# Two message-passing passes, layer normalisation, and a weighted graph convolution

A Trainium2 kernel in raw Bass, and a series of changes to it. Each change is traced through the code, then its result is given.

The first two passes run 101 groups of 1024 edges: the tensor engine forms pre-activations in PSUM banks 0 to 3, the vector engine adds the gathered rows, the scalar engine applies the ReLU, and the tensor engine sums messages per 64-node window into bank 4 or 5 by slot. The vector engine adds each window into `aggT` and raises `agg_added`, and `sums` waits for that count before it reuses a slot. Each batch also selects table rows into `ps_own` in bank 6, which the scalar engine copies to `own_rows`, and the second pass counts degrees with `degree_products`. The third pass applies the weighted convolution. All order between engines comes from explicit semaphores, and `flag`, set by two span tests that the check's edge lists meet, makes every engine take its `If` branch.

## The inputs

The reference program's inputs, by name, type and shape:

~~~text
x: float32 [3125, 128]
src: int32 [103125]
dst: int32 [103125]
edge_attr_32: float32 [103125, 32]
edge_weight: float32 [103125]
L0_gnn_We1: float32 [288, 128]
L0_gnn_be1: float32 [128]
L0_gnn_We2: float32 [128, 128]
L0_gnn_be2: float32 [128]
L0_gnn_bias: float32 [128]
L1_gnn_weight: float32 [128, 128]
L1_gnn_bias: float32 [128]
~~~

## The kernel

This version passes the check below. Parts that the changes do not touch are left out, as marked.

~~~python
import concourse.bass as bass
from concourse import mybir
from contextlib import ExitStack
P = 128
NODES = 3125
EDGES = 103125
CE = 32
TILES = 26
NPAD = TILES * P
CH = 8
HALF = CH // 2
GE = CH * P
NG = -(-EDGES // GE)
PAIRS = (NG - 1) // 2
W = 64
CW = 8
HI = -(-NODES // P)
MID = HI * P // 2
BATCHES = (NG - 5) // 4
OWN_AT = CH - 1
DEG_AT = 4 * BATCHES - 2
PARTS4 = [(0, 6), (6, 6), (12, 6), (18, 7)]
KEYS = HI * CW
NWIN = -(-NODES // W)
OFF = 8191
BLK = 2 * P
NBLK = NPAD // BLK
EPS = 1e-5
TURN = "EPPEPEP" * 2
SIZE = {"E": 2, "P": 1}
def groups_in(items):
    return sum(SIZE[kind] for kind in items)
TG = groups_in(TURN)
TURNS = NG // TG
E_TURN, P_TURN = TURN.count("E"), TURN.count("P")
E_LAST = E_TURN * TURNS
P_LAST = P_TURN * TURNS
E_LAG, P_LAG = 3, 2
QUADS = [(q, min(4, TILES - q)) for q in range(0, TILES, 4)]
PIECES = [(t, min(7, TILES - t)) for t in range(0, TILES, 7)]
OUT_ACT = [t for t in range(1, 20, 2)]
OUT_DVE = [t for t in range(TILES) if t not in OUT_ACT]
OUTS = [(0, 1), (1, 1), (2, 2)] + QUADS[1:]
FULL = NODES // P
REST = NODES - FULL * P
def build(nc, xT, src_g, src_em, src_row, dst_row, dst_em, w_em, eaT, We1, be1, We2, be2, bias0, W1T, bias1,
          out, p_dram, q_dram, z_dram, base_dram, span_dram, cbase_dram):
    f32, bf16, f16, i32 = mybir.dt.float32, mybir.dt.bfloat16, mybir.dt.float16, mybir.dt.int32
    ALU, ACT, AX = mybir.AluOpType, mybir.ActivationFunctionType, mybir.AxisListType
    ctx = ExitStack()
    with ctx:
        def sb(name, shape, dt=f32):
            return ctx.enter_context(nc.sbuf_tensor(name, shape, dt))
        def sem(name):
            return ctx.enter_context(nc.semaphore(name))
# ... lines 56 to 158 left out
        ps = ctx.enter_context(nc.psum_tensor("ps", [P, 8, 512], f32))
        def hot_bf(s):
            return hot[s][:, :, 1, :].bitcast(bf16)[:, :, 0:W]
        def ps_pre(s, h):
            return ps[:, 2 * s + h, :]
        def ps_agg(s):
            return ps[:, 4 + s, 0:W]
        def ps_cw(s):
            return ps[0:4, 4 + s, W:2 * W]
        ps_own = ps[:, 6, :]
        ps_deg = ps[:, 7, 0:TILES]
        ps_ids = ps[:, 7, :].bitcast(f16)[:, 0:4 * P]
        const_in = sem("const_in")
        meta_in = sem("meta_in")
        grp_in = sem("grp_in")
        x_in = [sem(f"x_in{i}") for i in range(len(PIECES))]
        xs_in = sem("xs_in")
        wpq_in = sem("wpq_in")
        be1_in = sem("be1_in")
        base_out = sem("base_out")
# ... lines 179 to 272 left out
        def again(p, g):
            return p > 0 or type(g) is not int or g >= 2
        def nth(p, g):
            return p * NG + g
        def is_own(g):
            return type(g) is not int or 3 <= g < NG - 2
        def gathered(g):
            return CH - 1 if is_own(g) or g == NG - 1 else CH
        USES = [PAIRS + 1, PAIRS]
        TAILS = [3 * USES[0] + 2, 3 * USES[1] + 2]
        def rows_of(p, s, h, g, k):
            if h == 0:
                return 16 * HALF * used(p, s, k)
            wide = 1 if type(g) is int and g in (0, 1) else 2 if s == 0 or (type(g) is int and g == NG - 2) else 1
            return k * 48 + 16 * (p * TAILS[s] + wide)
        def rows_of3(h, i, at, back=0):
            n = i * (P_TURN // 2) + TURN[:at].count("P") // 2 + 1 - back
            return n * (16 * HALF) + rows_before3(TURN[:at].count("P") % 2, h)
        def rows_before3(slot, h):
            return 2 * (16 * HALF * USES[slot] if h == 0 else 16 * TAILS[slot])
        def groups(eng, step):
            step(0, 0, 1, 1, 0)
            step(1, 1, 1, 2, 0)
            step(2, 0, 2, 3, 0)
            def four(q):
                step(q * 4 - 1, 1, q * 2, 0, q)
                step(q * 4, 0, q * 2 + 1, 1, q)
                step(q * 4 + 1, 1, q * 2 + 1, 2, q)
                step(q * 4 + 2, 0, q * 2 + 2, 3, q)
            with eng.Fori(1, BATCHES - 1) as q:
                four(q)
            four(BATCHES - 1)
            for g in range(4 * BATCHES - 1, NG):
                step(g, g % 2, g // 2 + 1, 0, None)
        def batch(p, q):
            return p * BATCHES + q
        def used(p, s, k):
            return p * (PAIRS + (1 if s == 0 else 0)) + k
        def turns(eng, step):
            def turn(i):
                for at, kind in enumerate(TURN):
                    step(i, at, i * TG + groups_in(TURN[:at]),
                         i * TURN.count(kind) + TURN[:at].count(kind))
# ... lines 316 to 318 left out
        def early(i, at):
            n = TURN[:at].count(TURN[at])
            return type(i) is int and i == 0 and n < (E_LAG if TURN[at] == "E" else P_LAG)
        def adds(i, at):
            if type(i) is int and i == 0:
                return sum(SIZE[TURN[a]] for a in range(at + 1) if not early(0, a))
            return i * TG + (groups_in(TURN[:at + 1]) - 2 * E_LAG - P_LAG)
        def place(kind, n):
            return [a for a, k in enumerate(TURN) if k == kind][n]
        def used3(i, at):
            r = TURN[:at].count("P")
            return 2 * (PAIRS + (1 if r % 2 == 0 else 0)) + i * (P_TURN // 2) + r // 2 + 1
        LAST_USE = 2 * (PAIRS + 1) + P_LAST // 2 + 1
        @block.sync
        def _(sp):
            sp.dma_start(dgrp, dst_row.rearrange("(g c p) -> g c p", c=CH, p=P)).then_inc(grp_in, 16)
            sp.dma_start(wpq[:, :, :], We1[0:2 * P, :].rearrange("(a f) n -> f a n", a=2)).then_inc(wpq_in, 16)
            for i in range(0, len(PIECES), 2):
                cols = slice(PIECES[i][0] * P, min(sum(PIECES[i]) * P, NODES))
                sp.dma_start(hT[:, cols], xT[:, cols]).then_inc(x_in[i], 16)
            sp.dma_start(be1_bc[:, :], be1.rearrange("(a n) -> a n", a=1).to_broadcast([P, P])).then_inc(be1_in, 16)
            sp.dma_start(dsts[:, :], dst_em).then_inc(meta_in, 16)
            sp.dma_start(ws[:, :], w_em).then_inc(meta_in, 16)
            sp.dma_start(srcs, src_em).then_inc(meta_in, 16)
            sp.dma_start(bias0_col[:, :], bias0.rearrange("(n a) -> n a", a=1)).then_inc(const_in, 16)
            for s in range(2):
                sp.dma_start(rhs[s][W:W + CE, :], We1[2 * P:2 * P + CE, :]).then_inc(rhs_const[s], 16)
            sp.wait_ge(dve_const, 2)
            sp.dma_start(be2_row[0:1, :], be2.rearrange("(a n) -> a n", a=1)).then_inc(const_in, 16)
            sp.dma_start(we2[:, :], We2).then_inc(const_in, 16)
            sp.dma_start(w1t[:, :], W1T).then_inc(const_in, 16)
            sp.dma_start(bias1_bc[:, :], bias1.rearrange("(a n) -> a n", a=1).to_broadcast([P, P])
                         ).then_inc(const_in, 16)
            sp.wait_ge(flag_ready, 1)
            fast = sp.value_load(flag[0:1, 0:1], min_val=0, max_val=1)
            for p in range(3):
                if p < 2:
                    sp.wait_ge(p_copied, 13 * (p + 1))
                    for s in range(2):
                        sp.dma_start(idx[s][:, :], src_g[s, :, :]).then_inc(idx_in[s], 16)
                    for q, (t0, n) in enumerate(QUADS):
                        sp.wait_ge(q_copied, 13 * p + (t0 + n) // 2)
                        sp.dma_start(q_dram.rearrange("(t p) f -> p t f", p=P)[:, t0:t0 + n, :],
                                     node_b[:, t0:t0 + n, :]).then_inc(q_out, 16)
                else:
                    for q, (t0, n) in enumerate(QUADS):
                        sp.wait_ge(z_even, (t0 + n) // 2)
                        sp.wait_ge(z_odd, (t0 + n) // 2)
                        sp.dma_start(z_dram.rearrange("(t p) f -> p t f", p=P)[:, t0:t0 + n, :],
                                     node_b[:, t0:t0 + n, :]).then_inc(z_out, 16)
                with sp.If(fast == 1):
                    def load(g, s, k, j, q):
                        first = type(g) is int and g < 2
                        old = p > 0 or not first
                        if old:
                            sp.wait_ge(oht_made, nth(p, g) - 1)
                        row = dst_row[bass.ds(g * GE, GE)].rearrange("(a n) -> a n", a=1)
                        sp.dma_start(dbc[s][:, :], row.to_broadcast([W, GE])).then_inc(dbc_in[s], 16)
                        if old:
                            if first:
                                sp.wait_ge(rows_in[s][1], 16 * p * TAILS[s])
                            else:
                                sp.wait_ge(rows_in[s][1], rows_of(p, s, 1, g - 2, k - 1))
                        if not first:
                            sp.dma_start(idx[s][:, :], src_g[bass.ds(g, 1), :, :].rearrange("a p k -> (a p) k")
                                         ).then_inc(idx_in[s], 16)
                        if old:
                            sp.wait_ge(pre_mm, 2 * (nth(p, g) - 1))
                        sp.dma_start(lhs[s][W:W + CE, :], eaT[:, bass.ds(g * GE, GE)]).then_inc(ea_in[s], 16)
                        if type(g) is int and g == 0:
                            sp.wait_ge(q_out, 16 * len(QUADS) * (p + 1))
                        sp.sem_inc(passed, 1)
                        b = sp.value_load(base_row[0:1, bass.ds(g, 1)], min_val=0, max_val=NODES - 1)
                        sp.dma_start(rhs[s][0:W, :], q_dram[bass.ds(b, W), :]).then_inc(qw_in[s], 16)
# ... lines 393 to 430 left out
        def _(pool):
            pool.iota(iota_row[:, :], pattern=[[1, W]], base=0, channel_multiplier=0,
                      allow_small_or_imprecise_dtypes=True).then_inc(pool_const, 1)
            pool.iota(iota_col[:, :], pattern=[[0, 1]], base=0, channel_multiplier=1,
                      allow_small_or_imprecise_dtypes=True).then_inc(pool_const, 1)
            pool.memset(ident[:, :], 0.0).then_inc(pool_const, 1)
            pool.iota(lane[:, :], pattern=[[0, 1]], base=0, channel_multiplier=1).then_inc(pool_const, 1)
            pool.iota(iota_key[:, :], pattern=[[1, KEYS]], base=0, channel_multiplier=0,
                      allow_small_or_imprecise_dtypes=True).then_inc(pool_const, 1)
            pool.iota(iota_lo[:, :], pattern=[[1, P]], base=0, channel_multiplier=0,
                      allow_small_or_imprecise_dtypes=True).then_inc(pool_const, 1)
            pool.iota(row_id[:, :], pattern=[[P, HI]], base=-MID, channel_multiplier=1,
                      allow_small_or_imprecise_dtypes=True).then_inc(pool_const, 1)
            pool.memset(cw[:, :], 0.0).then_inc(pool_const, 1)
            pool.memset(aggT[:, :], 0.0).then_inc(pool_const, 1)
            pool.wait_ge(pool_const, 9)
            pool.affine_select(out=ident[:, :], in_=ident[:, :], compare_op=ALU.not_equal, fill=1.0,
                               base=0, pattern=[[-1, P]], channel_multiplier=1).then_inc(pool_const, 1)
            pool.wait_ge(bounds, 10)
            pool.dma_start(base_dram.rearrange("(n a) -> n a", a=1), bint[:, :]).then_inc(base_out, 16)
            pool.dma_start(span_dram.rearrange("(n a) -> n a", a=2), spans[:, :]).then_inc(base_out, 16)
            pool.dma_start(cbase_dram.rearrange("(n a) -> n a", a=CH), cint[:, :]).then_inc(base_out, 16)
            pool.wait_ge(base_out, 48)
            brow = base_dram.rearrange("(a n) -> a n", a=1)
            pool.dma_start(span_row[:, :], span_dram.rearrange("(a n) -> a n", a=1)).then_inc(base_in, 16)
            pool.dma_start(base_row[:, :], brow).then_inc(base_in, 16)
            pool.dma_start(base_bc[:, :], brow.to_broadcast([P, NG])).then_inc(base_in, 16)
            pool.dma_start(cbase, cbase_dram.rearrange("(a n) -> a n", a=1).to_broadcast([P, NG * CH])
                           ).then_inc(base_in, 16)
            pool.wait_ge(flag_ready, 1)
            fast = pool.value_load(flag[0:1, 0:1], min_val=0, max_val=1)
            def rows(out_, table, index):
                return pool.indirect_dma_start(out=out_, out_offset=None, in_=table,
                                               in_offset=bass.IndirectOffsetOnAxis(ap=index, axis=0))
            for p in range(3):
                table = p_dram if p < 2 else z_dram
                if p < 2:
                    pool.wait_ge(p_out, 16 * len(QUADS) * (p + 1))
# ... lines 469 to 487 left out
                    def step3(i, at, g, n):
                        if TURN[at] == "P":
                            gather3(TURN[:at].count("P") % 2, used3(i, at),
                                    None if type(i) is int and n < 2 else n - 1)
# ... lines 492 to 511 left out
        def _(pe):
            pe.wait_ge(wpq_in, 16)
            pe.wait_ge(dve_const, 1)
            def pre_products(s, h, own=False):
                for c in range(h * HALF, (h + 1) * HALF):
                    open_ = own and c == OWN_AT
                    last = nc.tensor.matmul(ps_pre(s, h)[:, (c % HALF) * P:(c % HALF + 1) * P],
                                            lhs[s][:, c * P:(c + 1) * P], rhs[s][:, :], start=True, stop=not open_)
                return last
            def tally_products(s):
                for c in range(CH):
                    nc.tensor.matmul(ps_cw(s), tally[s][:, c, :], hot_bf(s)[:, c, :],
                                     start=(c == 0), stop=(c == CH - 1))
            def sum_products(p, s, c0, c1):
                for c in range(c0, c1):
                    last = nc.tensor.matmul(ps_agg(s), (msg if p < 2 else gat)[s][:, c, :],
                                            hot[s][:, c, (0 if p < 2 else 1), :], start=(c == 0), stop=(c == CH - 1))
                return last
            def scatter_products(p, s):
                if p == 0:
                    tally_products(s)
                return sum_products(p, s, 0, CH)
            for p in range(3):
# ... lines 535 to 551 left out
                if p == 0:
                    pe.wait_ge(flag_ready, 1)
                    fast = pe.value_load(flag[0:1, 0:1], min_val=0, max_val=1)
                    pe.wait_ge(const_in, 16 * 5)
                    pe.wait_ge(pool_const, 10)
                    pe.wait_ge(dve_const, 8)
                    for s in range(2):
                        pe.wait_ge(rhs_const[s], 16)
                def degree_products():
                    for t in range(TILES):
                        mm = nc.tensor.matmul(ps_deg[:, t:t + 1], cw[:, t * P:(t + 1) * P], parts[:, 0:1],
                                              start=True, stop=True)
                    mm.then_inc(deg_mm, 1)
                with pe.If(fast == 1):
                    def turn_ids(q):
                        for i in range(4):
                            col = own_ids[:, bass.ds(q * 4 + 3 + i, 1)].to_broadcast([P, P])
                            tr = nc.tensor.transpose(ps_ids[:, i * P:(i + 1) * P], col, ident16[:, :])
                        tr.then_inc(ids_turned, 1)
                    def own_part(j, q):
                        done = batch(p, q) * 4 + j
                        pe.wait_ge(shot_made, done + 1)
                        if j == 3 and not (type(q) is int and q == BATCHES - 1):
                            turn_ids(q + 1)
                        if j == 0:
                            if not (p == 0 and type(q) is int and q == 0):
                                pe.wait_ge(own_copied, batch(p, q))
                            if type(q) is int and q == 0:
                                pe.wait_ge(part_left, 2 * len(QUADS) * (p + 1))
                                pe.wait_ge(part_cut, 2 * len(QUADS) * (p + 1))
                        t0, n = PARTS4[j]
                        for t in range(t0, t0 + n):
                            for k in range(3):
                                mm = nc.tensor.matmul(ps_own, p_part[k][:, t, :],
                                                      shot[j % 2][:, t - t0, :, :].rearrange("p j e -> p (j e)"),
                                                      start=(t == 0 and k == 0), stop=(t == HI - 1 and k == 2))
                        mm.then_inc(own_mm, 1)
                    def products(g, s, k, j, q):
                        n = nth(p, g)
                        pe.wait_ge(oht_made, n + 1)
                        pe.wait_ge(ea_in[s], 16 * used(p, s, k))
                        pe.wait_ge(qw_in[s], 16 * used(p, s, k))
                        for h in range(2):
                            if again(p, g):
                                pe.wait_ge(pre_added, 2 * (n - 2) + h + 1)
                            last = pre_products(s, h, own=is_own(g))
                            if h == 1 and is_own(g):
                                pe.wait_ge(own_copied, batch(p, q))
                                last = nc.tensor.matmul(ps_pre(s, 1)[:, (OWN_AT % HALF) * P:], own_rows[:, j, :],
                                                        ident[:, :], start=False, stop=True)
                            last.then_inc(pre_mm, 1)
                    def sums(g, s):
                        n = nth(p, g)
                        if again(p, g):
                            pe.wait_ge(agg_added, n - 1)
                        if p == 0:
                            pe.wait_ge(hotw_made, g + 1)
                            tally_products(s)
                        else:
                            pe.wait_ge(hot_made, n + 1)
                        pe.wait_ge(relu_done, 2 * n + 1)
                        sum_products(p, s, 0, HALF)
                        pe.wait_ge(relu_done, 2 * n + 2)
                        sum_products(p, s, HALF, CH).then_inc(scat_mm, 1)
                    def step(g, s, k, j, q):
                        if q is not None:
                            own_part(j, q)
                        if type(g) is not int:
                            products(g + 1, 1 - s, k + s, (j + 1) % 4, q + 1 if j == 3 else q)
                        elif g < NG - 1:
                            products(g + 1, 1 - s, k + s, (g + 2) % 4, (g + 2) // 4)
                        sums(g, s)
                        if p == 1 and type(g) is int and g == DEG_AT:
                            degree_products()
                    def adjacency(q, m, first):
                        n = q * 2 + m
                        for b in range(CH // 2):
                            if b % 2 == 0:
                                pe.wait_ge(ehot_made, 2 * n + b // 2 + 1)
                            if not (first and m == 0):
                                pe.wait_ge(adj_copied, (n - 1) * (CH // 2) + b + 1)
# ... lines 633 to 644 left out
                    def merge_sums(q, slot, added):
                        pe.wait_ge(part_copied, q + 1)
                        pe.wait_ge(mrg_made, q + 1)
                        if added is not None:
                            pe.wait_ge(sums_added, added)
                        nc.tensor.matmul(ps[:, 7, 0:2 * W], part[:, :], mrg[slot][:, :], start=True, stop=True
                                         ).then_inc(merge_mm, 1)
                    def scatter3(m, slot, i, at, added):
                        for h in range(2):
                            pe.wait_ge(rows_in[slot][h], rows_of3(h, i, at) if at is not None else
                                       rows_before3(slot, h) + 16 * HALF * (P_LAST // 2 + 1))
                        pe.wait_ge(photw_made, m + 1)
                        if added is not None:
                            pe.wait_ge(sums_added, added)
                        scatter_products(2, slot).then_inc(pscat_mm, 1)
# ... lines 660 to 665 left out
                        adjacency(n, 0, start and r == 0)
                        if not (start and r < 2):
                            merge_sums(n - 2, (r + 1) % 3, None if start and r == 2 else adds(i, at))
                        if not (start and r < 1):
                            block_sums(n - 1, (r + 1) % 2, start and r == 1)
                        adjacency(n, 1, False)
                    if p < 2:
                        if p == 0:
                            pe.wait_ge(ids_kept, 2)
                        turn_ids(0)
                        products(0, 0, 1, 1, 0)
                        own_part(0, 0)
                        groups(pe, step)
                    else:
                        turns(pe, step3)
                        done = TG * TURNS - 2 * E_LAG - P_LAG
                        merge_sums(E_LAST - 2, (E_LAST - 2) % 3, done + 2)
                        block_sums(E_LAST - 1, 1, False)
                        merge_sums(E_LAST - 1, (E_LAST - 1) % 3, done + 6)
                        scatter3(P_LAST, 0, None, None, done + 3)
                with pe.Else():
                    if p == 1:
                        degree_products()
                    with pe.Fori(0, NG) as g:
                        n = nth(p, g)
                        if p < 2:
                            pe.wait_ge(g_lhs, n + 1)
                            pe.wait_ge(g_ea, 16 * (n + 1))
                            pe.wait_ge(g_qw, 16 * (n + 1))
                            for h in range(2):
                                last = pre_products(0, h)
                            last.then_inc(g_pre, 1)
# ... lines 698 to 704 left out
                def counted(b):
                    if b >= 4:
                        pe.wait_ge(cb_added, b - 3)
                    nc.tensor.matmul(ps[:, b % 4, 0:BLK], be2_row[:, :], cw[:, b * BLK:(b + 1) * BLK],
                                     start=True, stop=True).then_inc(cb_mm, 1)
                def updated(b):
                    nc.tensor.matmul(ps[:, 4 + b % 4, 0:BLK], we2[:, :], aggT[:, b * BLK:(b + 1) * BLK],
                                     start=True, stop=True).then_inc(m_mm, 1)
                if p == 0:
                    pe.wait_ge(agg_clear, 1)
# ... lines 715 to 719 left out
                if p == 1:
                    pe.wait_ge(agg_clear, 3)
                    pe.wait_ge(dchain, 1)
                    for b in range(NBLK + 2):
                        if b < NBLK:
# ... lines 725 to 758 left out
        def _(act):
# ... lines 760 to 762 left out
            def split_weight(k):
                nc.scalar.copy(w_part[k], ws[:, :] if k == 0 else w_left).then_inc(w_split, 1)
                act.wait_ge(w_split, 2 * k + 1)
                nc.scalar.copy(wp[:, k, :], w_part[k]).then_inc(w_kept, 1)
            for p in range(3):
                if p < 2:
# ... lines 769 to 783 left out
                    if p == 0:
                        act.wait_ge(meta_in, 48)
                        for k in range(3):
                            if k:
                                act.wait_ge(w_split, 2 * k)
                            split_weight(k)
                    def degree_roots():
                        act.wait_ge(dchain, 3)
                        nc.scalar.activation(dtmp[:, :], dtmp[:, :], ACT.Sqrt).then_inc(ln_std, 1)
                    with act.If(fast == 1):
                        def one_hots(g, s, k):
                            n = nth(p, g)
                            act.wait_ge(dbc_in[s], 16 * used(p, s, k))
                            if again(p, g):
                                act.wait_ge(pre_mm, 2 * (n - 1))
                            nc.scalar.activation(lhs[s][0:W, :], dbc[s][:, :], ACT.Abs,
                                                 bias=base_p[0:W, bass.ds(g, 1)], scale=-1.0).then_inc(away_made, 1)
                            act.wait_ge(away_made, n + 1)
                            nc.scalar.activation(lhs[s][0:W, :], lhs[s][0:W, :], ACT.Relu, bias=1.0, scale=-1.0
                                                 ).then_inc(oht_made, 1)
                        def relu(g, s, k, j, q):
                            if type(g) is not int or g < NG - 1:
                                one_hots(g + 1, 1 - s, k + s)
                            if j == 3 and q is not None:
                                act.wait_ge(own_mm, batch(p, q) * 4 + 4)
                                nc.scalar.copy(own_rows[:, :, :], ps_own.rearrange("p (j e) -> p j e", e=P)
                                               ).then_inc(own_copied, 1)
                            n = nth(p, g)
                            added = gathered(g)
# ... lines 813 to 816 left out
                            if added < CH:
                                nc.scalar.activation(msg[s][:, added, :], ps_pre(s, 1)[:, (added % HALF) * P:], ACT.Relu)
                            m = msg[s][:, HALF:added, :]
                            nc.scalar.activation(m, m, ACT.Relu).then_inc(relu_done, 1)
                            if p == 1 and type(g) is int and g == DEG_AT + 2:
                                degree_roots()
                        for q, (t0, n) in enumerate(QUADS):
                            n = min(n, HI - t0)
                            nc.scalar.copy(p_part[0][:, t0:t0 + n, :], node_a[:, t0:t0 + n, :]).then_inc(part_cut, 1)
                        if p == 0:
                            act.wait_ge(rel_ready, 2)
                        one_hots(0, 0, 1)
                        for q, (t0, n) in enumerate(QUADS):
                            n = min(n, HI - t0)
                            act.wait_ge(part_left, 2 * len(QUADS) * p + q + 1)
                            nc.scalar.copy(p_part[1][:, t0:t0 + n, :], rest[:, t0:t0 + n, :]).then_inc(part_cut, 1)
                        groups(act, relu)
                    with act.Else():
                        if p == 1:
                            degree_roots()
                        with act.Fori(0, NG) as g:
                            act.wait_ge(g_add, 2 * nth(p, g) + 2)
                            nc.scalar.activation(msg[0][:, :, :], msg[0][:, :, :], ACT.Relu).then_inc(g_relu, 1)
                if p == 1:
                    act.wait_ge(p_out, 2 * 16 * len(QUADS))
                    for q, (t0, n) in enumerate(QUADS):
                        act.wait_ge(u_tr, q + 1)
                        nc.scalar.copy(node_a[:, t0:t0 + n, :],
                                       ps[:, q % 4, 0:n * P].rearrange("p (t f) -> p t f", f=P)).then_inc(u_copied, 1)
                    act.wait_ge(ln_var, TILES)
                    nc.scalar.activation(std[:, :], mv[:, :, 1], ACT.Sqrt, bias=eps[:, 0:1]).then_inc(ln_std, 1)
# ... lines 848 to 852 left out
                    for q, (t0, n) in enumerate(QUADS):
                        act.wait_ge(z_tr, q + 1)
                        nc.scalar.copy(aggT[:, t0 * P:(t0 + n) * P], ps[:, q % 4, 0:n * P]).then_inc(z_copied, 1)
            def twice_x():
                act.wait_ge(ln_scale, 4)
                for t in range(1, TILES, 2):
                    nc.scalar.activation(x1[:, t, :], node_a[:, t, :], ACT.Identity, bias=xshift[:, t:t + 1],
                                         scale=xscale[:, t:t + 1]).then_inc(x_odd, 1)
            with act.If(fast == 1):
# ... lines 862 to 870 left out
                def copy_sums(q, first):
                    act.wait_ge(part_mm, q + 1)
                    if not first:
                        act.wait_ge(merge_mm, q)
                    nc.scalar.copy(part[:, :], ps[:, 6, 0:P]).then_inc(part_copied, 1)
                def step3(i, at, g, n):
                    r = TURN[:at].count(TURN[at])
# ... lines 878 to 910 left out
        def _(dve):
            V = nc.vector
            V.memset(hT[:, NODES:NPAD], 0.0).then_inc(dve_const, 1)
            V.memset(be2_row[:, :], 0.0).then_inc(dve_const, 1)
            V.memset(parts[:, :], 1.0).then_inc(dve_const, 1)
            dve.wait_ge(dve_const, 3)
            V.memset(parts[0:1, :], 0.0).then_inc(dve_const, 1)
            V.memset(ones[:, :], 1.0).then_inc(dve_const, 1)
            V.memset(eps[:, :], EPS).then_inc(dve_const, 1)
            for s in range(2):
                V.memset(tally[s][:, :, :], 1.0).then_inc(dve_const, 1)
            for s in range(3):
                V.memset(mrg[s][:, :], 0.0).then_inc(mrg_clear, 1)
            dve.wait_ge(grp_in, 16)
            V.tensor_reduce(cmin[:, :], dgrp, AX.X, ALU.min).then_inc(bounds, 1)
            V.scalar_tensor_tensor(dreal, dgrp, float(NODES), dgrp, ALU.is_lt, ALU.mult
                                   ).then_inc(bounds, 1)
            dve.wait_ge(bounds, 2)
            V.tensor_reduce(cmax[:, :], dreal, AX.X, ALU.max).then_inc(bounds, 1)
            V.tensor_reduce(bmin[:, :], cmin[:, :], AX.X, ALU.min).then_inc(bounds, 1)
            V.tensor_copy(cint[:, :], cmin[:, :]).then_inc(bounds, 1)
            dve.wait_ge(bounds, 5)
            V.tensor_reduce(bmax[:, :], cmax[:, :], AX.X, ALU.max).then_inc(bounds, 1)
            V.tensor_tensor(cspan[:, :], cmax[:, :], cmin[:, :], ALU.subtract).then_inc(bounds, 1)
            V.tensor_copy(bint[:, :], bmin[:, :]).then_inc(bounds, 1)
            dve.wait_ge(bounds, 8)
            V.tensor_tensor(spans[:, 0:1], bmax[:, :], bmin[:, :], ALU.subtract).then_inc(bounds, 1)
            V.tensor_reduce(spans[:, 1:2], cspan[:, :], AX.X, ALU.max).then_inc(bounds, 1)
            def flags():
                dve.wait_ge(base_in, 64)
                V.tensor_reduce(span_max[:, :], span_row[:, :].rearrange("a (n k) -> a k n", k=2), AX.X, ALU.max
                                ).then_inc(bounds, 1)
                dve.wait_ge(bounds, 11)
                V.tensor_single_scalar(fits[:, 0:1], span_max[:, 0:1], float(W), ALU.is_lt).then_inc(bounds, 1)
                V.tensor_single_scalar(fits[:, 1:2], span_max[:, 1:2], float(CW), ALU.is_lt).then_inc(bounds, 1)
                dve.wait_ge(bounds, 13)
                V.tensor_tensor(flag[:, :], fits[:, 0:1], fits[:, 1:2], ALU.mult).then_inc(flag_ready, 1)
            def chunk_lanes():
                V.tensor_single_scalar(src_hi, srcs, 7, ALU.arith_shift_right).then_inc(chunk_ready, 1)
                V.tensor_single_scalar(srcs, srcs, P - 1, ALU.bitwise_and).then_inc(chunk_ready, 1)
                V.tensor_tensor(key[:, :], dsts[:, :], cbase, ALU.subtract).then_inc(chunk_ready, 1)
                V.tensor_scalar(lane_hi[:, :], lane[:, :], CH * CW - 1, CW.bit_length() - 1, ALU.bitwise_and,
                                ALU.arith_shift_right).then_inc(chunk_ready, 1)
# ... lines 954 to 960 left out
            def chunk_columns():
# ... lines 962 to 965 left out
                V.tensor_tensor(picked.rearrange("r (g c) -> r g c", c=CH), cbase.rearrange("r (g c) -> r g c", c=CH),
                                mine[:, :].unsqueeze(1).to_broadcast([P, NG, CH]), ALU.mult).then_inc(chunk_ready, 1)
                dve.wait_ge(chunk_ready, 11)
                V.tensor_reduce(mcol[:, :], picked.rearrange("r (g c) -> r g c", c=CH), AX.X, ALU.add
# ... lines 970 to 974 left out
            def one_hot(s, ids, window):
                return V.tensor_tensor(hot[s][:, :, 0, :], window[:, :].unsqueeze(1).to_broadcast([P, CH, W]),
                                       ids.unsqueeze(2).to_broadcast([P, CH, W]), ALU.is_equal)
            def tally_up(s, g):
                V.tensor_copy(tally[s][:, :, 1:4].rearrange("p c w -> p w c"), wp[:, :, bass.ds(g * CH, CH)])
                return V.tensor_copy(hot_bf(s), hot[s][:, :, 0, :])
            def weigh(s, g):
                return V.tensor_tensor(hot[s][:, :, 1, :], hot[s][:, :, 0, :],
                                       ws[:, bass.ds(g * CH, CH)].unsqueeze(2).to_broadcast([P, CH, W]), ALU.mult)
            def join():
# ... lines 985 to 988 left out
                dve.wait_ge(ln_std, 1)
                V.reciprocal(dtmp[:, :], dtmp[:, :]).then_inc(dchain, 1)
                dve.wait_ge(dchain, 4)
                V.tensor_tensor(dinv[:, :], dtmp[:, :], dmask[:, :], ALU.mult).then_inc(dchain, 1)
            def fast_steps(eng, scatter_hots, table_parts, vector_step, add_window, p):
                scatter_hots(0, 0)
# ... lines 995 to 999 left out
            def weight_left(k):
                dve.wait_ge(w_split, 2 * k + 1)
                V.tensor_tensor(w_left, ws[:, :] if k == 0 else w_left, w_part[k], ALU.subtract).then_inc(w_split, 1)
            def twice_x():
                dve.wait_ge(ln_scale, 4)
                for t in range(0, TILES, 2):
                    V.tensor_scalar(x1[:, t, :], node_a[:, t, :], mv[:, t, 0:1], xscale[:, t:t + 1],
                                    ALU.subtract, ALU.mult).then_inc(x_even, 1)
            dve.wait_ge(be1_in, 16)
            for p in range(3):
                if p < 2:
                    if p:
                        dve.wait_ge(q_out, 16 * len(QUADS))
                    for j in range(TILES // 2):
                        dve.wait_ge(q_mm, 13 * p + j + 1)
                        V.tensor_tensor(node_b[:, 2 * j:2 * j + 2, :],
                                        ps[:, 4 + j % 4, 0:2 * P].rearrange("p (t f) -> p t f", t=2),
                                        be1_bc[:, :].unsqueeze(1).to_broadcast([P, 2, P]), ALU.add
                                        ).then_inc(q_copied, 1)
                    if p == 0:
                        flags()
                        dve.wait_ge(flag_ready, 1)
                        fast = dve.value_load(flag[0:1, 0:1], min_val=0, max_val=1)
                        dve.wait_ge(pool_const, 10)
                        V.tensor_scalar(base_p[:, :], base_bc[:, :], iota_col[:, 0:1], None, ALU.add
                                        ).then_inc(rel_ready, 1)
                        dve.wait_ge(meta_in, 48)
                        V.tensor_tensor(drel[:, :].rearrange("p (g c) -> p g c", c=CH),
                                        dsts[:, :].rearrange("p (g c) -> p g c", c=CH),
                                        base_bc[:, :].unsqueeze(2).to_broadcast([P, NG, CH]), ALU.subtract
                                        ).then_inc(rel_ready, 1)
                    if p == 0:
                        V.tensor_scalar(own_ids[:, :].unsqueeze(2),
# ... lines 1033 to 1037 left out
                        dve.wait_ge(w_kept, 3)
                        dve.wait_ge(rel_ready, 2)
                        dve.wait_ge(dve_const, 8)
                        dve.wait_ge(const_in, 16 * 5)
                    else:
                        dve.wait_ge(agg_clear, 2)
                def degrees():
                    dve.wait_ge(deg_mm, 1)
                    V.tensor_scalar_add(deg[:, :], ps_deg, 1.0).then_inc(dchain, 1)
                    dve.wait_ge(dchain, 1)
                    V.tensor_single_scalar(dmask[:, :], deg[:, :], 0.0, ALU.is_gt).then_inc(dchain, 1)
                    dve.wait_ge(dchain, 2)
                    V.tensor_copy(dtmp[:, :], ones[:, 0:1].to_broadcast([P, TILES])).then_inc(bounds, 1)
                    dve.wait_ge(bounds, 14)
                    V.copy_predicated(dtmp[:, :], dmask[:, :].bitcast(mybir.dt.uint32), deg[:, :]
                                      ).then_inc(dchain, 1)
                with dve.If(fast == 1):
                    def add_window(g, s):
# ... lines 1056 to 1072 left out
                    def table_parts():
# ... lines 1074 to 1080 left out
                        for q, (t0, n) in enumerate(QUADS):
                            n = min(n, HI - t0)
                            dve.wait_ge(part_cut, base + len(QUADS) + q + 1)
                            V.tensor_tensor(p_part[2][:, t0:t0 + n, :], rest[:, t0:t0 + n, :],
                                            p_part[1][:, t0:t0 + n, :], ALU.subtract).then_inc(part_left, 1)
                        dve.wait_ge(part_left, base + 2 * len(QUADS))
                        dve.wait_ge(p_out, 16 * len(QUADS) * (p + 1))
                        own_hots(0, 0)
                        own_hots(1, 0)
                    def own_hots(j, q):
                        done = batch(p, q) * 4 + j
                        if j == 0:
                            dve.wait_ge(ids_turned, batch(p, q) + 1)
                        if not (p == 0 and type(q) is int and q == 0 and j < 2):
                            dve.wait_ge(own_mm, done - 1)
# ... lines 1096 to 1135 left out
                    def add_sums(kind, g, n, bank, before):
                        if before is None:
                            dve.wait_ge(z_copied, len(QUADS))
                        for m in range(SIZE[kind]):
# ... lines 1140 to 1142 left out
                            if before is not None or m > 0:
                                dve.wait_ge(sums_added, m if before is None else before + m)
                            a = aggT[:, bass.ds(b, W)]
                            V.tensor_tensor(a, a, ps[:, bank, m * W:(m + 1) * W], ALU.add).then_inc(sums_added, 1)
# ... lines 1147 to 1172 left out
                    def back(kind, r, at):
                        r -= E_LAG if kind == "E" else P_LAG
                        per = E_TURN if kind == "E" else P_TURN
                        here = groups_in(TURN[:at])
                        return here - groups_in(TURN[:place(kind, r % per)]) + (0 if r >= 0 else TG)
# ... lines 1178 to 1268 left out
                    def tile_stats(t):
                        dve.wait_ge(u_copied, t // 4 + 1)
                        V.bn_stats(stats[:, t, :], node_a[:, t, :]).then_inc(ln_stats, 1)
# ... lines 1272 to 1325 left out
def kernel(**inputs):
# ... lines 1327 to 1348 left out
    args = {n: nc.dram_tensor(n, a.shape, mybir.dt.from_np(a.dtype), kind="ExternalInput").ap()
            for n, a in arrays.items()}
    out = nc.dram_tensor("out", (NODES, P), f32, kind="ExternalOutput").ap()
    scratch = {n: nc.dram_tensor(n, (NPAD, P), f32, kind="Internal").ap() for n in ("p_dram", "q_dram", "z_dram")}
    build(nc, out=out, base_dram=nc.dram_tensor("base_dram", (NG,), i32, kind="Internal").ap(),
          cbase_dram=nc.dram_tensor("cbase_dram", (NG * CH,), i32, kind="Internal").ap(),
          span_dram=nc.dram_tensor("span_dram", (2 * NG,), f32, kind="Internal").ap(), **scratch, **args)
# ... lines 1356 to 1358 left out
~~~

## The check

Each version is built for the chip and then run in the instruction-level simulator with its race detector on. The run must end, and the outputs must be finite and agree with the reference within bounds. A version can fail by a data race (a PSUM bank conflict among them), a semaphore race, a deadlock, NaN or inf, wrong values, a read of memory that it has not written, or a refusal by the build. The simulator fills memory that was never written with NaN and refuses most reads of bytes that still belong to an earlier tile.

## Change 1, to the kernel above

~~~diff
--- before.py
+++ after.py
@@ -166,7 +166,7 @@
         def ps_cw(s):
             return ps[0:4, 4 + s, W:2 * W]
         ps_own = ps[:, 6, :]
-        ps_deg = ps[:, 7, 0:TILES]
+        ps_deg = ps[:, 4, P:P + TILES]
         ps_ids = ps[:, 7, :].bitcast(f16)[:, 0:4 * P]
         const_in = sem("const_in")
         meta_in = sem("meta_in")
@@ -343,12 +343,6 @@
             sp.dma_start(bias0_col[:, :], bias0.rearrange("(n a) -> n a", a=1)).then_inc(const_in, 16)
             for s in range(2):
                 sp.dma_start(rhs[s][W:W + CE, :], We1[2 * P:2 * P + CE, :]).then_inc(rhs_const[s], 16)
-            sp.wait_ge(dve_const, 2)
-            sp.dma_start(be2_row[0:1, :], be2.rearrange("(a n) -> a n", a=1)).then_inc(const_in, 16)
-            sp.dma_start(we2[:, :], We2).then_inc(const_in, 16)
-            sp.dma_start(w1t[:, :], W1T).then_inc(const_in, 16)
-            sp.dma_start(bias1_bc[:, :], bias1.rearrange("(a n) -> a n", a=1).to_broadcast([P, P])
-                         ).then_inc(const_in, 16)
             sp.wait_ge(flag_ready, 1)
             fast = sp.value_load(flag[0:1, 0:1], min_val=0, max_val=1)
             for p in range(3):
@@ -366,6 +360,12 @@
                         sp.wait_ge(z_odd, (t0 + n) // 2)
                         sp.dma_start(z_dram.rearrange("(t p) f -> p t f", p=P)[:, t0:t0 + n, :],
                                      node_b[:, t0:t0 + n, :]).then_inc(z_out, 16)
+                if p == 0:
+                    sp.dma_start(be2_row[0:1, :], be2.rearrange("(a n) -> a n", a=1)).then_inc(const_in, 16)
+                    sp.dma_start(we2[:, :], We2).then_inc(const_in, 16)
+                    sp.dma_start(w1t[:, :], W1T).then_inc(const_in, 16)
+                    sp.dma_start(bias1_bc[:, :], bias1.rearrange("(a n) -> a n", a=1).to_broadcast([P, P])
+                                 ).then_inc(const_in, 16)
                 with sp.If(fast == 1):
                     def load(g, s, k, j, q):
                         first = type(g) is int and g < 2
@@ -586,6 +586,13 @@
                                                       shot[j % 2][:, t - t0, :, :].rearrange("p j e -> p (j e)"),
                                                       start=(t == 0 and k == 0), stop=(t == HI - 1 and k == 2))
                         mm.then_inc(own_mm, 1)
+                    def keep_clock():
+                        pe.wait_ge(own_copied, batch(p, BATCHES))
+                        for t in range(6):
+                            for k in range(3):
+                                nc.tensor.matmul(ps_own, p_part[k][:, t, :],
+                                                 shot[0][:, t, :, :].rearrange("p j e -> p (j e)"),
+                                                 start=True, stop=True)
                     def products(g, s, k, j, q):
                         n = nth(p, g)
                         pe.wait_ge(oht_made, n + 1)
@@ -620,6 +627,8 @@
                             products(g + 1, 1 - s, k + s, (j + 1) % 4, q + 1 if j == 3 else q)
                         elif g < NG - 1:
                             products(g + 1, 1 - s, k + s, (g + 2) % 4, (g + 2) // 4)
+                        if q is None:
+                            keep_clock()
                         sums(g, s)
                         if p == 1 and type(g) is int and g == DEG_AT:
                             degree_products()
@@ -823,13 +832,15 @@
                         for q, (t0, n) in enumerate(QUADS):
                             n = min(n, HI - t0)
                             nc.scalar.copy(p_part[0][:, t0:t0 + n, :], node_a[:, t0:t0 + n, :]).then_inc(part_cut, 1)
-                        if p == 0:
-                            act.wait_ge(rel_ready, 2)
-                        one_hots(0, 0, 1)
+                        if p == 1:
+                            one_hots(0, 0, 1)
                         for q, (t0, n) in enumerate(QUADS):
                             n = min(n, HI - t0)
                             act.wait_ge(part_left, 2 * len(QUADS) * p + q + 1)
                             nc.scalar.copy(p_part[1][:, t0:t0 + n, :], rest[:, t0:t0 + n, :]).then_inc(part_cut, 1)
+                        if p == 0:
+                            act.wait_ge(rel_ready, 2)
+                            one_hots(0, 0, 1)
                         groups(act, relu)
                     with act.Else():
                         if p == 1:
~~~

The change moves `ps_deg` into bank 4 with `DEG_AT` unchanged, issues four constant loads after the first `q_dram` stores, adds `keep_clock` matmuls, and delays the first pass's `one_hots(0, 0, 1)`. Two things are to be checked: whether `keep_clock` overwrites `ps_own` only after its last copy, and whether `degree_products`, issued right after `sums` at `DEG_AT`, is ordered against the vector engine's read of `ps_agg(0)`.

Batches 0 to 23 each end in one scalar-engine copy of `ps_own` to `own_rows`, which raises `own_copied`: 24 per pass, the last at group 94. `keep_clock` runs at groups 95 to 100, where q is `None`, behind `pe.wait_ge(own_copied, batch(p, BATCHES))`, which is 24 and then 48. `products` for group 95 has already waited for the same count in step 94. The overwrite of `ps_own` follows its last copy.

`DEG_AT` is 94, in slot 0, so `sums(94, 0)` fills `ps_agg(0)` in bank 4 and its last matmul raises `scat_mm`. `degree_products` follows with no wait and writes columns 128 to 153 of that bank. The vector engine reads group 94's sums once they are complete, which can be while these 26 products run. That add is the 196th, and the tensor engine first asks for 196 in `sums(96, 0)`, where n is 197. The Trainium skill's PSUM page counts a matmul write against a vector read in one bank and quadrant as a collision even on disjoint columns. Nothing orders the two, so they race.

Verdict: it fails with a data race.

Result: the version failed with a data race.

~~~text
PsumBankConflict: PSUM bank conflict (core 0): DVE READ(ps) and the earlier PE WRITE(ps) both use PSUM bank 4, partitions 0-31, and nothing orders them: the earlier instruction is PE instruction #8181 and engine DVE is only synchronized with PE instructions through #8171. Two engines may not access one 2048-byte PSUM bank within the same 32-partition quadrant at the same time, reads included and whether or not their bytes overlap (here partitions 0-127 on PE and 0-127 on DVE): the bank is one single-ported RAM per partition and the hardware does not arbitrate. On trn2 the NEFF runs to completion and NRT reports TRAINIUM_NC_ERROR_TYPE_PSUM_COLLISION (NRT_EXEC_COMPLETED_WITH_ERR, code 1004), a colliding read can return corrupted data and a colliding Activation or DVE write is mostly dropped; measured for every pairing of a PE write, an Activation read or write and a DVE read or write in one block, clean across quadrants and across banks. Order the two with a semaphore wait, or put them on different banks. (neuron-cc's scheduler fences such pairs, in a pass concourse does not run; Tile serializes the accesses to each PSUM bank.)
[cut]
~~~

## Change 2, to the kernel above

~~~diff
--- before.py
+++ after.py
@@ -343,12 +343,6 @@
             sp.dma_start(bias0_col[:, :], bias0.rearrange("(n a) -> n a", a=1)).then_inc(const_in, 16)
             for s in range(2):
                 sp.dma_start(rhs[s][W:W + CE, :], We1[2 * P:2 * P + CE, :]).then_inc(rhs_const[s], 16)
-            sp.wait_ge(dve_const, 2)
-            sp.dma_start(be2_row[0:1, :], be2.rearrange("(a n) -> a n", a=1)).then_inc(const_in, 16)
-            sp.dma_start(we2[:, :], We2).then_inc(const_in, 16)
-            sp.dma_start(w1t[:, :], W1T).then_inc(const_in, 16)
-            sp.dma_start(bias1_bc[:, :], bias1.rearrange("(a n) -> a n", a=1).to_broadcast([P, P])
-                         ).then_inc(const_in, 16)
             sp.wait_ge(flag_ready, 1)
             fast = sp.value_load(flag[0:1, 0:1], min_val=0, max_val=1)
             for p in range(3):
@@ -366,6 +360,12 @@
                         sp.wait_ge(z_odd, (t0 + n) // 2)
                         sp.dma_start(z_dram.rearrange("(t p) f -> p t f", p=P)[:, t0:t0 + n, :],
                                      node_b[:, t0:t0 + n, :]).then_inc(z_out, 16)
+                if p == 0:
+                    sp.dma_start(be2_row[0:1, :], be2.rearrange("(a n) -> a n", a=1)).then_inc(const_in, 16)
+                    sp.dma_start(we2[:, :], We2).then_inc(const_in, 16)
+                    sp.dma_start(w1t[:, :], W1T).then_inc(const_in, 16)
+                    sp.dma_start(bias1_bc[:, :], bias1.rearrange("(a n) -> a n", a=1).to_broadcast([P, P])
+                                 ).then_inc(const_in, 16)
                 with sp.If(fast == 1):
                     def load(g, s, k, j, q):
                         first = type(g) is int and g < 2
~~~

The change moves the loads of `be2_row`, `we2`, `w1t` and `bias1_bc` behind the first pass's `q_dram` stores and drops the `dve_const` wait in front of them. Two things are to be checked: whether the memset of `be2_row` is still ordered before its load, and whether `p_copied` and `q_copied` reach their counts without any engine first needing `const_in` at 80.

`V.memset(be2_row[:, :], 0.0)` is the second of three memsets that each raise `dve_const`, and `dve.wait_ge(dve_const, 3)` follows on the same engine. The vector engine goes on only when all three are complete, and `flags()` raises `flag_ready` after that. The sync queue passes `sp.wait_ge(flag_ready, 1)` before its pass loop, so the memset still precedes the moved load.

`const_in` gets 16 from `bias0_col` and 64 from the four loads, 80 in all. On the vector engine the wait for `16 * 5` stands after the 13 additions that raise `q_copied` and after `flags()`. On the tensor engine it stands behind `pe.wait_ge(flag_ready, 1)`, and `flag_ready` follows additions that need `q_mm` at 13. No table product stands between that block and the branch, so both tables' products precede the wait. The scalar engine's printed first-pass waits before its branch name `meta_in` and `w_split`. So no printed wait ahead of `p_copied` and `q_copied` at 13 needs `const_in` at 80; the stores and the four loads go out, and both waits are met.

Verdict: it passes the check.

Result: the version passed the check.

## Change 3, on top of change 2

~~~diff
--- before.py
+++ after.py
@@ -586,6 +586,13 @@
                                                       shot[j % 2][:, t - t0, :, :].rearrange("p j e -> p (j e)"),
                                                       start=(t == 0 and k == 0), stop=(t == HI - 1 and k == 2))
                         mm.then_inc(own_mm, 1)
+                    def keep_clock():
+                        pe.wait_ge(own_copied, batch(p, BATCHES))
+                        for t in range(6):
+                            for k in range(3):
+                                nc.tensor.matmul(ps_own, p_part[k][:, t, :],
+                                                 shot[0][:, t, :, :].rearrange("p j e -> p (j e)"),
+                                                 start=True, stop=True)
                     def products(g, s, k, j, q):
                         n = nth(p, g)
                         pe.wait_ge(oht_made, n + 1)
@@ -620,6 +627,8 @@
                             products(g + 1, 1 - s, k + s, (j + 1) % 4, q + 1 if j == 3 else q)
                         elif g < NG - 1:
                             products(g + 1, 1 - s, k + s, (g + 2) % 4, (g + 2) // 4)
+                        if q is None:
+                            keep_clock()
                         sums(g, s)
                         if p == 1 and type(g) is int and g == DEG_AT:
                             degree_products()
@@ -672,6 +681,8 @@
                     if p < 2:
                         if p == 0:
                             pe.wait_ge(ids_kept, 2)
+                        else:
+                            pe.wait_ge(dchain, 1)
                         turn_ids(0)
                         products(0, 0, 1, 1, 0)
                         own_part(0, 0)
@@ -684,8 +695,6 @@
                         merge_sums(E_LAST - 1, (E_LAST - 1) % 3, done + 6)
                         scatter3(P_LAST, 0, None, None, done + 3)
                 with pe.Else():
-                    if p == 1:
-                        degree_products()
                     with pe.Fori(0, NG) as g:
                         n = nth(p, g)
                         if p < 2:
@@ -823,13 +832,15 @@
                         for q, (t0, n) in enumerate(QUADS):
                             n = min(n, HI - t0)
                             nc.scalar.copy(p_part[0][:, t0:t0 + n, :], node_a[:, t0:t0 + n, :]).then_inc(part_cut, 1)
-                        if p == 0:
-                            act.wait_ge(rel_ready, 2)
-                        one_hots(0, 0, 1)
+                        if p == 1:
+                            one_hots(0, 0, 1)
                         for q, (t0, n) in enumerate(QUADS):
                             n = min(n, HI - t0)
                             act.wait_ge(part_left, 2 * len(QUADS) * p + q + 1)
                             nc.scalar.copy(p_part[1][:, t0:t0 + n, :], rest[:, t0:t0 + n, :]).then_inc(part_cut, 1)
+                        if p == 0:
+                            act.wait_ge(rel_ready, 2)
+                            one_hots(0, 0, 1)
                         groups(act, relu)
                     with act.Else():
                         if p == 1:
~~~

The change adds `keep_clock` matmuls, makes the tensor engine wait for `dchain` before the second pass's `turn_ids(0)`, removes `degree_products` from its `Else` branch, and delays the first pass's `one_hots(0, 0, 1)`. Two things are to be checked: whether `deg_mm` is still raised for `degrees` on the `Else` path, and whether `dchain` can reach 1 before the tensor engine passes that wait.

`deg_mm` is raised by the last matmul of `degree_products`. Its call in `pe.Else` is removed, and the other stands in `step` for `g == DEG_AT`, inside the `If` branch. On the `Else` path `deg_mm` would stay 0, `degrees` would never pass `dve.wait_ge(deg_mm, 1)`, and the tail's `pe.wait_ge(dchain, 1)` on the tensor engine could not be met. That is a fault, but with `fast` at 1 the branch is not entered, so another stop is met first.

On the `If` path the second pass begins on the tensor engine with the new `pe.wait_ge(dchain, 1)`, before `turn_ids(0)`. The first pass raised `ids_turned` 24 times. On the vector engine `own_hots(0, 0)` in `table_parts` waits for `batch(p, q) + 1`, which is 25, and only `turn_ids(0)` can supply it. `dchain` is first raised in `degrees`, behind `deg_mm`, which the tensor engine raises at group 94, past the same wait. The tensor engine waits for `dchain`, the vector engine for `ids_turned`, and neither can move.

Verdict: it deadlocks.

Result: the version deadlocked.

~~~text
DeadlockException: Deadlock detected!
simulate(): machine quiescent with 15 timeline(s) still parked — deadlock:
  Core 0: DVE waits for PE, PE waits for DVE.
  The program has branches, so an instruction said to be still to come may never run.
  Core 0: DVE is stuck at I-9093 (EventSemaphore, just before kernel.py:1109): ids_turned (Sem157) is 24 and must be >= 25. PE I-4281 (Matmult, kernel.py:569) would add 1, but comes 3 instructions after I-4278, where PE is stuck; 2 more instructions would add to it.
  Core 0: PE is stuck at I-4278 (Matmult, kernel.py:569): dchain (Sem191) is 0 and must be >= 1. DVE I-9623 (TensorScalarPtr, kernel.py:1057) would add 1, but comes 229 instructions after I-9093, where DVE is stuck; 9 more instructions would add to it.
[cut]
~~~

## Change 4, on top of change 2

~~~diff
--- before.py
+++ after.py
@@ -166,7 +166,7 @@
         def ps_cw(s):
             return ps[0:4, 4 + s, W:2 * W]
         ps_own = ps[:, 6, :]
-        ps_deg = ps[:, 7, 0:TILES]
+        ps_deg = ps[:, 4, P:P + TILES]
         ps_ids = ps[:, 7, :].bitcast(f16)[:, 0:4 * P]
         const_in = sem("const_in")
         meta_in = sem("meta_in")
@@ -338,8 +338,19 @@
                 sp.dma_start(hT[:, cols], xT[:, cols]).then_inc(x_in[i], 16)
             sp.dma_start(be1_bc[:, :], be1.rearrange("(a n) -> a n", a=1).to_broadcast([P, P])).then_inc(be1_in, 16)
             sp.dma_start(dsts[:, :], dst_em).then_inc(meta_in, 16)
+            sp.wait_ge(bounds, 10)
+            sp.dma_start(base_dram.rearrange("(n a) -> n a", a=1), bint[:, :]).then_inc(base_out, 16)
+            sp.dma_start(span_dram.rearrange("(n a) -> n a", a=2), spans[:, :]).then_inc(base_out, 16)
+            sp.dma_start(cbase_dram.rearrange("(n a) -> n a", a=CH), cint[:, :]).then_inc(base_out, 16)
             sp.dma_start(ws[:, :], w_em).then_inc(meta_in, 16)
             sp.dma_start(srcs, src_em).then_inc(meta_in, 16)
+            sp.wait_ge(base_out, 48)
+            brow = base_dram.rearrange("(a n) -> a n", a=1)
+            sp.dma_start(base_row[:, :], brow).then_inc(base_in, 16)
+            sp.dma_start(base_bc[:, :], brow.to_broadcast([P, NG])).then_inc(base_in, 16)
+            sp.dma_start(span_row[:, :], span_dram.rearrange("(a n) -> a n", a=1)).then_inc(base_in, 16)
+            sp.dma_start(cbase, cbase_dram.rearrange("(a n) -> a n", a=1).to_broadcast([P, NG * CH])
+                         ).then_inc(base_in, 16)
             sp.dma_start(bias0_col[:, :], bias0.rearrange("(n a) -> n a", a=1)).then_inc(const_in, 16)
             for s in range(2):
                 sp.dma_start(rhs[s][W:W + CE, :], We1[2 * P:2 * P + CE, :]).then_inc(rhs_const[s], 16)
@@ -446,17 +457,6 @@
             pool.wait_ge(pool_const, 9)
             pool.affine_select(out=ident[:, :], in_=ident[:, :], compare_op=ALU.not_equal, fill=1.0,
                                base=0, pattern=[[-1, P]], channel_multiplier=1).then_inc(pool_const, 1)
-            pool.wait_ge(bounds, 10)
-            pool.dma_start(base_dram.rearrange("(n a) -> n a", a=1), bint[:, :]).then_inc(base_out, 16)
-            pool.dma_start(span_dram.rearrange("(n a) -> n a", a=2), spans[:, :]).then_inc(base_out, 16)
-            pool.dma_start(cbase_dram.rearrange("(n a) -> n a", a=CH), cint[:, :]).then_inc(base_out, 16)
-            pool.wait_ge(base_out, 48)
-            brow = base_dram.rearrange("(a n) -> a n", a=1)
-            pool.dma_start(span_row[:, :], span_dram.rearrange("(a n) -> a n", a=1)).then_inc(base_in, 16)
-            pool.dma_start(base_row[:, :], brow).then_inc(base_in, 16)
-            pool.dma_start(base_bc[:, :], brow.to_broadcast([P, NG])).then_inc(base_in, 16)
-            pool.dma_start(cbase, cbase_dram.rearrange("(a n) -> a n", a=1).to_broadcast([P, NG * CH])
-                           ).then_inc(base_in, 16)
             pool.wait_ge(flag_ready, 1)
             fast = pool.value_load(flag[0:1, 0:1], min_val=0, max_val=1)
             def rows(out_, table, index):
@@ -823,13 +823,15 @@
                         for q, (t0, n) in enumerate(QUADS):
                             n = min(n, HI - t0)
                             nc.scalar.copy(p_part[0][:, t0:t0 + n, :], node_a[:, t0:t0 + n, :]).then_inc(part_cut, 1)
-                        if p == 0:
-                            act.wait_ge(rel_ready, 2)
-                        one_hots(0, 0, 1)
+                        if p == 1:
+                            one_hots(0, 0, 1)
                         for q, (t0, n) in enumerate(QUADS):
                             n = min(n, HI - t0)
                             act.wait_ge(part_left, 2 * len(QUADS) * p + q + 1)
                             nc.scalar.copy(p_part[1][:, t0:t0 + n, :], rest[:, t0:t0 + n, :]).then_inc(part_cut, 1)
+                        if p == 0:
+                            act.wait_ge(rel_ready, 2)
+                            one_hots(0, 0, 1)
                         groups(act, relu)
                     with act.Else():
                         if p == 1:
@@ -1008,6 +1010,8 @@
             dve.wait_ge(be1_in, 16)
             for p in range(3):
                 if p < 2:
+                    if p == 0:
+                        flags()
                     if p:
                         dve.wait_ge(q_out, 16 * len(QUADS))
                     for j in range(TILES // 2):
@@ -1017,7 +1021,6 @@
                                         be1_bc[:, :].unsqueeze(1).to_broadcast([P, 2, P]), ALU.add
                                         ).then_inc(q_copied, 1)
                     if p == 0:
-                        flags()
                         dve.wait_ge(flag_ready, 1)
                         fast = dve.value_load(flag[0:1, 0:1], min_val=0, max_val=1)
                         dve.wait_ge(pool_const, 10)
~~~

The change moves the bounds transfers from the Pool queue to the sync queue, runs `flags` before the `node_b` additions, places `ps_deg` in bank 4, and delays the first pass's `one_hots(0, 0, 1)`. Two things are to be checked: whether the sync queue's `bounds` and `base_out` waits depend on no transfer queued behind them, and whether `degree_products` is ordered against the read of `ps_agg(0)`.

The vector engine raises `bounds` ten times, from `cmin` to `spans[:, 1:2]`. The chain starts at `dve.wait_ge(grp_in, 16)`, and the `dgrp` load that meets it is the first transfer on the sync queue; the other waits in the chain are on the vector engine's own counts. `base_out` reaches 48 from the three stores placed directly behind the `bounds` wait. `flags` needs `base_in` at 64 from the four loads after that, and `be1_bc`, which the vector engine awaits earlier, is already issued. Neither sync wait depends on a transfer queued behind it.

`degree_products` runs after `sums(94, 0)` of the second pass, number 101 + 94 = 195. The sums lie in `ps[:, 4, 0:W]` and the degrees go to `ps[:, 4, P:P + TILES]`. The last sum matmul raises `scat_mm`, which frees the vector engine to read, and 26 degree matmuls follow it with no wait. Group 94's add brings `agg_added` to 196, first asked for in `sums(96, 0)`. The Trainium skill's PSUM page says to guard by bank and quadrant, not by address. Write and read share bank 4 unordered, which is a race.

Verdict: it fails with a data race.

Result: the version failed with a data race.

~~~text
PsumBankConflict: PSUM bank conflict (core 0): DVE READ(ps) and the earlier PE WRITE(ps) both use PSUM bank 4, partitions 0-31, and nothing orders them: the earlier instruction is PE instruction #8073 and engine DVE is only synchronized with PE instructions through #8063. Two engines may not access one 2048-byte PSUM bank within the same 32-partition quadrant at the same time, reads included and whether or not their bytes overlap (here partitions 0-127 on PE and 0-127 on DVE): the bank is one single-ported RAM per partition and the hardware does not arbitrate. On trn2 the NEFF runs to completion and NRT reports TRAINIUM_NC_ERROR_TYPE_PSUM_COLLISION (NRT_EXEC_COMPLETED_WITH_ERR, code 1004), a colliding read can return corrupted data and a colliding Activation or DVE write is mostly dropped; measured for every pairing of a PE write, an Activation read or write and a DVE read or write in one block, clean across quadrants and across banks. Order the two with a semaphore wait, or put them on different banks. (neuron-cc's scheduler fences such pairs, in a pass concourse does not run; Tile serializes the accesses to each PSUM bank.)
[cut]
~~~
